# A change to a kernel

A Trainium2 kernel in raw Bass. Each change is traced through the code before it is run; then its result is given, and at the end why.

## The inputs

The reference program's inputs, by name, type and shape:

~~~text
x: float32 [6250, 512]
src: int32 [100000]
dst: int32 [100000]
node_vec1: float32 [6250, 1]
L0_gnn_W1: float32 [512, 8]
L0_gnn_b1: float32 [8]
L0_gnn_gamma: float32 [8]
L0_gnn_beta: float32 [8]
L0_gnn_W2: float32 [8, 512]
L0_gnn_b2: float32 [512]
L0_ffn_w_gate: float32 [1408, 512]
L0_ffn_w_up: float32 [1408, 512]
L0_ffn_w_down: float32 [512, 1408]
L1_gnn_alpha: float32 []
L1_gnn_W: float32 [512, 512]
L1_gnn_b: float32 [512]
L1_ffn_switch_w: float32 [16, 512]
L1_ffn_switch_b: float32 [16]
L1_ffn_expert_w: float32 [16, 512, 512]
L1_ffn_expert_b: float32 [16, 512]
~~~

## The kernel

This version passes the check below. Parts that the changes do not touch are left out, as marked.

~~~python
import concourse.bass as bass
from concourse import mybir
from contextlib import ExitStack
F32 = mybir.dt.float32
F32R = mybir.dt.float32r
BF16 = mybir.dt.bfloat16
F16 = mybir.dt.float16
I32 = mybir.dt.int32
I16 = mybir.dt.int16
U32 = mybir.dt.uint32
ALU = mybir.AluOpType
ACT = mybir.ActivationFunctionType
AX = mybir.AxisListType.X
ds = bass.ds
P = 128
N = 6250
D = 512
DK = D // P
NT = -(-N // P)
LAST = N - (NT - 1) * P
G = 7
E = 100000
EB = 7
EP = 112
C = EB * EP
U = 20
# ... lines 27 to 34 left out
Q = 7
# ... lines 36 to 44 left out
AHEAD = 3
# ... lines 46 to 50 left out
HT = -(-NT // 2)
# ... lines 52 to 56 left out
DX = max(CX, CN * Q)
RING = 4
BY_R = -(-(1 << 16) // RING)
assert all(n * BY_R >> 16 == n // RING for n in range(256))
LANDING = 4
# ... lines 62 to 67 stand in the diff
F = 1408
FB = F // P
NX = 16
CAP = int(1.2 * N / NX)
ET = -(-CAP // P)
XW = D + 4
FIRST = 64
EPS = 1e-5
# ... lines 76 to 78 left out
class Steps:
    def __init__(self, eng, sem):
        self.eng, self.sem, self.n, self.i, self.per = eng, sem, 0, None, 0
    def body(self, i, per, first=0):
# ... lines 83 to 86 left out
    def step(self, ins):
        ins.then_inc(self.sem, 1)
        if self.i is None:
            self.n += 1
            self.eng.wait_ge(self.sem, self.n)
        else:
            self.k += 1
            self.eng.wait_ge(self.sem, self.i * self.per + (self.start + self.k))
def bc(ap, shape):
    return ap.to_broadcast(list(shape))
def wait_alone(eng, sem, value, fence):
    eng.wait_ge(sem, value)
    eng.sem_inc(fence, 1)
def gather_units(nc, pool, table, srcT, msg, landed, msg_ready, first=0):
    def arrived(u):
        pool.wait_ge(landed[u % 2], ((u - first) // 2 + 1) * V * 16)
        pool.sem_inc(msg_ready, V // VS)
    for u in range(first, CV):
        for c in range(u * V, (u + 1) * V):
            nc.gpsimd.indirect_dma_start(msg[:, c, :], None, table,
                                         bass.IndirectOffsetOnAxis(ap=srcT[:, c:c + 1], axis=0)).then_inc(landed[u % 2], 16)
# ... lines 108 to 118 left out
    both = eng.value_load(ranges[0:1, ds(t, 1)], min_val=UNITS, max_val=(CU + 1) * UNITS + C - 1)
# ... lines 120 to 124 left out
def build_unit(nc, dve, c0, units, units_done, dstT, first, numbers, rel, onehot, msg, rest, mstage, split, related, ready, used, msg_ready):
    with dve.Fori(0, units) as b:
# ... lines 127 to 131 left out
        nc.vector.tensor_copy(hi, msg[:, at, :]).then_inc(split, 1)
# ... lines 133 to 140 left out
        full = (P, U // 2, P, 2)
# ... lines 142 to 148 left out
    both = nc.s_assert_within(eng.snap(ahead), UNITS, (CU + 1) * UNITS + C - 1, skip_runtime_bounds_check_because="checked when it was loaded")
# ... lines 150 to 152 left out
def build_units_beside(nc, dve, t, ahead, units_done, room, ranges, numbers, rel, pairs, related, ready, used):
    c0, units = range_loaded(nc, dve, ahead)
    dve.reg_mov(room, 1)
    with dve.Fori(0, units):
# ... lines 157 to 159 left out
        full = (P, U // 2, P, 2)
# ... lines 161 to 204 left out
        last = nc.tensor.matmul(acc[j * HX:(j + 1) * HX, :], zerob[:], identb[:], start=False, stop=True)
    return last
GROUPS = ((0, 1, 2, 3), (4, 5, 6))
def groups(loop, part):
    def run(steps, body, g):
        ks = GROUPS[g]
        for step, j in steps:
# ... lines 212 to 215 left out
    first = {(FB - 1, 0.5): [(part.prepare, 0)], (FB - 1, 2): [(part.build, 0)]}
# ... lines 217 to 274 left out
class Part:
    def __init__(self, gate=nothing, up=nothing, low=nothing, down=nothing, prepare=nothing, build=nothing, sums=nothing, layer1=nothing,
                 stats=nothing, scale=nothing, norm=nothing, turn=nothing, residual=nothing, stats_rows=nothing, scale_rows=nothing,
# ... lines 278 to 280 left out
        self.prepare = prepare
        self.build, self.sums, self.layer1 = build, sums, layer1
# ... lines 283 to 289 stand in the diff
            return ctx.enter_context(nc.sbuf_tensor(name, shape, dt))
        def pb(ctx, name, shape, dt):
            return ctx.enter_context(nc.psum_tensor(name, shape, dt))
        stage_sems = []
        def sem(name):
            stage_sems.append(nc.alloc_semaphore(name=name))
            return stage_sems[-1]
# ... lines 297 to 300 left out
        def dram(name, shape, dt):
            return nc.dram_tensor(name, shape, dt, kind="Internal").ap()
# ... lines 303 to 313 left out
        ident = sb(whole, "ident", [P, P], F32)
        identb = sb(whole, "identb", [P, P], BF16)
        iota = sb(whole, "iota", [P, P], F32)
        srcT = sb(whole, "srcT", [P, C], I32)
        dstT = sb(whole, "dstT", [P, DX], I16)
# ... lines 319 to 331 left out
        lanes4 = sb(convs, "lanes4", [P, 4], F32)
        scaling = sb(convs, "scaling", [P, 2], F32)
# ... lines 334 to 354 stand in the diff
            pres = sb(ctx, "pres", [EP, 3, EB, NT], F32)
            cid = sb(ctx, "cid", [EP, 2, EB], F32)
            span = sb(ctx, "span", [EP, 2, NT], F32)
# ... lines 358 to 375 stand in the diff
            top = sb(ctx, "top_a", [P, 2], F32)
            bits = sb(ctx, "bits", [1, 4], I32)
            one = sb(ctx, "one", [1, P], F32)
            lane = sb(ctx, "lane_a", [P, 2], I32)
            HU = 14
            HG = C // (G * HU)
            HB = 4
# ... lines 383 to 416 stand in the diff
                sp.dma_start(extremes.rearrange("m (p b) -> p m b", p=EP), mm[:]).then_inc(s["ext_out"], 16)
                sp.wait_ge(s["ranges"], 1)
                sp.dma_start(lasts, row[0:1, 0, :]).then_inc(s["ext_out"], 16)
                sp.wait_ge(s["lows"], 1)
                sp.dma_start(lo_rows.rearrange("(p c) q -> p (c q)", p=EP), low_b[:]).then_inc(s["ext_out"], 16)
                sp.wait_ge(s["highs"], 1)
                sp.dma_start(hi_rows.rearrange("(p c) q -> p (c q)", p=EP), high_b[:]).then_inc(s["ext_out"], 16)
                sp.wait_ge(s["ext_out"], 64)
                sp.wait_ge(s["hid1"], 1)
                sp.dma_start(hid1_rows.rearrange("(p t) f -> p t f", t=NT), packed[:]).then_inc(s["stored"], 16)
                sp.wait_ge(s["stored"], 16)
# ... lines 428 to 439 stand in the diff
                               allow_small_or_imprecise_dtypes=True)
                nc.gpsimd.iota(cid[:, 1, :], [[-1, EB]], base=1000, channel_multiplier=-EB,
                               allow_small_or_imprecise_dtypes=True)
# ... lines 443 to 450 stand in the diff
                nc.gpsimd.memset(lanes4[:, 2:3], 1.0)
                nc.gpsimd.iota(lanes4[:, 0:1], [[0, 1]], base=0, channel_multiplier=-1, allow_small_or_imprecise_dtypes=True)
                nc.gpsimd.iota(lanes4[:, 3:4], [[0, 1]], base=P, channel_multiplier=1, allow_small_or_imprecise_dtypes=True)
                own.step(nc.gpsimd.memset(outside4[:], 0.0))
                for c in range(4):
                    own.step(nc.gpsimd.affine_select(out=outside4[:, c], in_=outside4[:, c], compare_op=ALU.not_equal, fill=OUTSIDE, base=c * HQ,
                                                     pattern=[[0, H], [1, HT]], channel_multiplier=-1))
                pool.sem_inc(s["lanes"], 1)
# ... lines 459 to 488 stand in the diff
                        dve.wait_ge(s["hist_used"], n - HB + 1)
                    lo_pairs, hi_pairs = (ids_[:, n * HU:(n + 1) * HU].rearrange("p (g j) -> p g j", j=2).unsqueeze(2) for ids_ in (lo_b, hi_b))
                    nc.vector.tensor_tensor(ol[:, n % HB], bc(number2[:].unsqueeze(1), (P, HP, P, 2)), bc(lo_pairs, (P, HP, P, 2)),
                                            ALU.is_equal).then_inc(s["ol"], 1)
# ... lines 493 to 498 stand in the diff
                    own.step(nc.vector.tensor_reduce(mm[:, 1, :], hi_f[:], AX, ALU.max))
                def spans():
                    full = (EP, EB, NT)
                    tiles = bc(iota[0:EP, 0:NT].unsqueeze(1), full)
                    own.step(nc.vector.tensor_tensor(pres[:, 0], bc(mm[:, 0, :].unsqueeze(2), full), tiles, ALU.is_le))
                    own.step(nc.vector.tensor_tensor(pres[:, 1], bc(mm[:, 1, :].unsqueeze(2), full), tiles, ALU.is_ge))
# ... lines 505 to 508 left out
                    dve.sem_inc(s["span"], 1)
                def span_rows():
                    dve.wait_ge(s["span_ps"], 1)
                    nc.vector.tensor_reduce(spanr[:], pL[0][0:2 * NT, 0:EP], AX, ALU.max).then_inc(s["spanr"], 1)
                def tile_ranges():
                    dve.wait_ge(s["row_ps"], 1)
# ... lines 515 to 522 left out
                    own.step(nc.vector.tensor_single_scalar(rowi[0:1, 1, :], rowi[0:1, 0, :], 16, ALU.arith_shift_right))
                    own.step(nc.vector.tensor_copy(r[5], rowi[0:1, 1, :]))
                    own.step(nc.vector.scalar_tensor_tensor(r[4], r[5], float(UNITS), r[2], ALU.mult, ALU.add))
                    own.step(nc.vector.memset(ranges[0:1, NT:NT + 1], UNITS))
# ... lines 527 to 584 stand in the diff
                dve.wait_ge(s["top_ps"], 1)
# ... lines 586 to 595 stand in the diff
                own.step(nc.vector.tensor_tensor(packed[:, :, H:H2], scaled1[:], packed[:, :, 0:H], ALU.subtract))
                dve.sem_inc(s["hid1"], 1)
                fill_table(nc, table1, packed)
                own.step(nc.vector.tensor_scalar_max(invdeg[:], pD[:, 0:NT], 1.0))
                own.step(nc.vector.reciprocal(invdeg[:], invdeg[:]))
# ... lines 601 to 675 stand in the diff
                    n = i * HG + m
                    pe.wait_ge(s["ol"], n + 1)
                    pe.wait_ge(s["oh"], n + 1)
# ... lines 679 to 696 stand in the diff
        ffn = whole.enter_context(ExitStack())
        wgu_hi = sb(ffn, "wgu_hi", [P, 2 * FB, DK, P], F32R)
# ... lines 699 to 703 left out
        s = {n: sem("b_" + n) for n in (
            "numbered ext_in small_in wq signs ps hi lo_done dve msg onehot used agg var std hid2 stored halves "
            "tail picked d_wq d_signs d_ps d_hi d_lo d_out evens odds besides prod reduced far related staged fetched pool tables".split())}
        w_in = sem("b_w_in")
        wd_in = sem("b_wd_in")
        lo_in = [sem(f"b_lo_in{j}") for j in range(LP)]
        hi_in = [sem(f"b_hi_in{j}") for j in range(2)]
        landed = [sem(f"b_landed{h}") for h in range(2)]
        with ExitStack() as ctx:
# ... lines 713 to 716 left out
            var = sb(ctx, "bvar", [P, NT], F32)
            rstd = sb(ctx, "rstd", [P, NT], F32)
            nw = sb(ctx, "bnw", [P, NT], F32)
# ... lines 720 to 728 left out
            numbers = number2[:]
# ... lines 730 to 766 left out
            def _(sp):
# ... lines 768 to 803 left out
                for g in range(M):
# ... lines 805 to 808 left out
                    for back in (0, 5):
                        kind, i = piece_at(g, back)
# ... lines 811 to 830 left out
            def _(dve):
                own = Steps(dve, s["dve"])
                def quantize(size, sign, q, n, signs, done):
                    full = (P, n, P)
                    total, scale, half = (sc[:, j, 0:n] for j in range(3))
# ... lines 836 to 890 left out
                for g in range(M):
# ... lines 892 to 896 left out
                    for back in (5, 3, 0):
                        kind, i = piece_at(g, back)
# ... lines 899 to 916 left out
                lists = ext[0:1].rearrange("a m (u q) -> a m u q", q=Q)
# ... lines 918 to 960 left out
                full = (P, NT, H)
# ... lines 962 to 968 left out
                own.step(nc.vector.tensor_reduce(mean[:], agg[:], AX, ALU.add))
                own.step(nc.vector.tensor_scalar_mul(mean[:], mean[:], 1.0 / H))
                tt(agg[:], agg[:], per_node(mean), ALU.subtract)
# ... lines 972 to 978 stand in the diff
                tt(agg[:], agg[:], gamma_, ALU.mult)
# ... lines 980 to 988 left out
            def _(act):
# ... lines 990 to 1005 left out
                def down(i, m):
# ... lines 1007 to 1010 left out
                    nc.scalar.copy(wdT[:, 0, g, :], pW[:, m % 2, 0:g.stop - g.start, :]).then_inc(s["d_hi"], 1)
                def low(p):
# ... lines 1013 to 1015 left out
                    nc.scalar.activation(far[:], lo8[:, p % LP, :], ACT.Abs, bias=lanes4[:, 0:1]).then_inc(s["far"], 1)
# ... lines 1017 to 1019 left out
                    nc.scalar.activation(los[:, p % LP, 0, :], far[:], ACT.Relu, bias=lanes4[:, 2:3], scale=-1.0).then_inc(s["evens"], 1)
                def high(q):
# ... lines 1022 to 1024 left out
                    nc.scalar.activation(beside[:, q % 2, :], hi4[:, q % 2, :], ACT.Abs, bias=lanes4[:, 1:2]).then_inc(s["besides"], 1)
                def upper_half(q):
                    act.wait_ge(s["reduced"], (q + 1) * MB)
                    nc.scalar.copy(msg[:, q * 4 * MB:(q + 1) * 4 * MB, 0:H], picked[:, q % 2]).then_inc(s["halves"], 1)
# ... lines 1029 to 1035 left out
                for g in range(M):
# ... lines 1037 to 1042 left out
                    for back in (4, 1):
                        kind, i = piece_at(g, back)
# ... lines 1045 to 1067 left out
            def _(pe):
                def products(g):
# ... lines 1070 to 1074 left out
                    for k in range(4):
                        into = pG[g % AHEAD][:, k // 2, k % 2 * H * HT:(k % 2 + 1) * H * HT]
# ... lines 1077 to 1103 left out
                for g in range(M):
                    for back in (4, 1):
                        kind, i = piece_at(g, back)
# ... lines 1107 to 1130 left out
        x_in = [sem(f"c_x_in{k}") for k in range(G)]
# ... lines 1132 to 1134 left out
        with ExitStack() as ctx:
# ... lines 1136 to 1138 left out
            xn = sb(ctx, "xn", [P, 2, D], F32)
            turned = ExitStack()
            xT = [sb(turned, f"xT{g}", [P, 2, DK, len(ks) * P], F32R) for g, ks in enumerate(GROUPS)]
# ... lines 1142 to 1303 left out
                def layer1(i, k, j):
                    T = i * G + k
                    if opens(i, k):
                        wait_alone(pe, s["aggT"], T + 1, s["fence_pe"])
                    elif j == 0:
                        wait_alone(pe, s["aggT"], T + len(GROUPS[int(k >= 4)]), s["fence_pe"])
                    else:
                        wait_alone(pe, s["relu"], T, s["fence_pe"])
                    nc.tensor.matmul(layer_at(i, k), aggT[:, j, :], w2b[:], start=True, stop=True).then_inc(s["conv"], 1)
                def turn(i, k, j):
                    T = i * G + k
                    wait_alone(pe, s["xn"], T + 1, s["fence_pe"])
                    if not opens(i, k):
                        wait_alone(pe, s["xT_lo"], T + 1, s["fence_pe"])
                    into = turn_at(i, k)
                    for c in range(DK):
                        last = nc.tensor.transpose(into[:, c, :], xn[:, j % 2, c * P:(c + 1) * P], ident[:])
                    last.then_inc(s["xT_ps"], 1)
# ... lines 1322 to 1383 left out
                def layer1(i, k, j):
                    T = i * G + k
                    act.wait_ge(s["conv"], T + 1)
                    if j >= 2:
                        act.wait_ge(s["x1"], T - 1)
                    elif not (isinstance(i, int) and i == 0 and k < 4):
                        act.wait_ge(s["row_lo"], T - j - (2 if k < 4 else 3))
                    nc.scalar.activation(xn[:, j % 2, :], layer_at(i, k), ACT.Relu, scale=dinv[:, ds(T, 1)]).then_inc(s["relu"], 1)
# ... lines 1392 to 1395 left out
                def norm(i, k, j):
                    T, g = i * G + k, int(k >= 4)
                    act.wait_ge(s["rs"], i * 2 + (g + 1))
                    if j >= 2:
                        act.wait_ge(s["xT_ps"], T - 1)
                    nc.scalar.activation(xn[:, j % 2, :], xr[:, k, :], ACT.Identity, bias=rs[:, 0, j, 1:2],
                                         scale=rs[:, 0, j, 0:1]).then_inc(s["xn"], 1)
                def turn(i, k, j):
                    T, g = i * G + k, int(k >= 4)
                    act.wait_ge(s["xT_ps"], T + 1)
                    nc.scalar.copy(xT[g][:, 0, :, j * P:(j + 1) * P], turn_at(i, k)).then_inc(s["xT_hi"], 1)
# ... lines 1407 to 1477 left out
                    build_unit(nc, dve, *at_tile.pop(0), units_done, dstT, first_id[:], numbers, rel, pairs, msg, mrest, mstage, s["split"], s["related"], s["onehot"], s["used"], s["msg"])
                    own.step(nc.vector.tensor_scalar_add(first_id[:], first_id[:], float(P)))
                def layer1(i, k, j):
                    T = i * G + k
                    if isinstance(i, int) and i == 0:
                        dve.wait_ge(s["small_in"], SMALL_IN)
                    dve.wait_ge(s["relu"], T + 1)
                    dve.wait_ge(x_in[k], (i + 1) * 16)
                    nc.vector.scalar_tensor_tensor(xr[:, k, :], xn[:, j % 2, :], nv[:, ds(T, 1)], xr[:, k, :],
                                                   ALU.mult, ALU.add).then_inc(s["x1"], 1)
# ... lines 1488 to 1511 left out
                def turn(i, k, j):
                    T, g = i * G + k, int(k >= 4)
                    dve.wait_ge(s["xT_hi"], T + 1)
                    nc.vector.tensor_tensor(xT[g][:, 1, :, j * P:(j + 1) * P], turn_at(i, k),
                                            xT[g][:, 0, :, j * P:(j + 1) * P].bitcast(F32), ALU.subtract).then_inc(s["xT_lo"], 1)
# ... lines 1517 to 1573 left out
        with ExitStack() as ctx:
# ... lines 1575 to 1607 left out
            st = sb(ctx, "dst", [P, G, 6], F32)
# ... lines 1609 to 1615 left out
            top = sb(ctx, "top", [P, G], F32)
# ... lines 1617 to 1619 left out
            base = sb(ctx, "base", [P, G + 1, NX], F32)
# ... lines 1621 to 1777 left out
                def load(i, k):
                    T = i * G + k
                    wait_alone(sp, s["x3"], T + (FREE - 1), s["fence_sp"])
                    sp.dma_start(res[:, third_of(k), :], x2_rows[ds(T * P, P), :]).then_inc(s["loads"], 16)
                    wait_alone(sp, s["loads"], T * 16 + 16, s["loaded"])
# ... lines 1783 to 1891 left out
                def turn(i, k):
                    T = i * G + k
                    wait_alone(pe, s["xf"], T + 1, s["fence_pe"])
                    two = isinstance(i, int) and i == G - 1 and k > 0
                    wait_alone(pe, s["xT"], T + FREE - int(two), s["fence_pe"])
                    into, _ = turned_rows(i, k)
                    for c in range(DK):
                        last = nc.tensor.transpose(into[:, c, :], xf[:, k % 2, c * P:(c + 1) * P], ident[:])
                    last.then_inc(s["xT_ps"], 1)
# ... lines 1901 to 1971 left out
                act.sem_inc(s["cleared"], 1)
# ... lines 1973 to 1993 left out
                def norm(i, k):
                    T = i * G + k
                    act.wait_ge(s["rs"], i + 1)
                    wait_alone(act, s["xT_ps"], T + before(k), s["fence_act"])
                    nc.scalar.activation(xf[:, k % 2, :], agg_at(T), ACT.Identity, bias=scales_at(i)[:, 1, k:k + 1],
                                         scale=scales_at(i)[:, 0, k:k + 1]).then_inc(s["xf"], 1)
                def turn(i, k):
                    T = i * G + k
                    act.wait_ge(s["xT_ps"], T + (1 + FREE))
                    two = isinstance(i, int) and i == G - 1 and k > 0
                    act.wait_ge(s["logits"], T + FREE - int(two))
                    turned, into = turned_rows(i, k)
                    nc.scalar.copy(into, turned[:]).then_inc(s["xT"], 1)
# ... lines 2007 to 2080 left out
            def _(dve):
# ... lines 2082 to 2147 left out
                def stats(i, _):
# ... lines 2149 to 2153 left out
                    dve.sem_inc(s["var"], 1)
                def scales(i, _):
                    wait_alone(dve, s["std"], i + 1, s["fence_dve"])
                    rs = scales_at(i)
                    newton(nc, own, rs[:, 0, :], var[:], nw[:])
                    own.step(nc.vector.scalar_tensor_tensor(rs[:, 1, :], mv[:, :, 0], -1.0, rs[:, 0, :], ALU.mult, ALU.mult))
                    dve.sem_inc(s["rs"], 1)
                full = (P, G, NX)
# ... lines 2162 to 2200 left out
                def place_token(i, _):
                    rs, fin = scales_at(i), finish_at(i)
# ... lines 2203 to 2282 left out
def newton(nc, own, r, v, t):
    own.step(nc.vector.reciprocal(r, r))
    own.step(nc.vector.tensor_mul(t, v, r))
    own.step(nc.vector.tensor_mul(t, t, r))
    own.step(nc.vector.tensor_scalar(t, t, -0.5, 1.5, ALU.mult, ALU.add))
    own.step(nc.vector.tensor_mul(r, r, t))
def scale_of(nc, own, top, bits):
    e, both = bits[0:1, 0:1], bits[0:1, 2:4]
# ... lines 2291 to 2301 left out
def split3(nc, own, out3, val, rest):
    parts = [out3[:, 0:NT, j * H:(j + 1) * H] for j in range(3)]
    r = [rest[:, j, :].rearrange("p (t f) -> p t f", f=H) for j in range(2)]
    own.step(nc.vector.tensor_copy(parts[0], val[:]))
    own.step(nc.vector.tensor_tensor(r[0], val[:], parts[0], ALU.subtract))
# ... lines 2307 to 2312 stand in the diff
        'L1_ffn_switch_w', 'L1_ffn_switch_b', 'L1_ffn_expert_w', 'L1_ffn_expert_b']
def kernel(**inputs):
    import numpy as np
    import concourse.bacc as bacc
    from concourse.bass_utils import run_bass_kernel_spmd
    nc = bacc.Bacc("TRN2", target_bir_lowering=False, num_devices=1)
# ... lines 2319 to 2329 stand in the diff
    return r.results[0]["out_0"]
~~~

## The check

Each version is built for the chip and then run in the instruction-level simulator with its race detector on. The run must end, and the outputs must be finite and agree with the reference within bounds. A version can fail by a data race, a semaphore race, a deadlock, NaN or inf, wrong values, a read of memory that it has not written, or a refusal by the build. The simulator fills memory that was never written with NaN and refuses most reads of bytes that still belong to an earlier tile. The race detector takes semaphore waits and drains, with what follows from them, as order. Queue order serves between TensorE's matmuls and transposes, except in the row-tile case below; on another engine it does not order a compute instruction's write after an earlier compute instruction's read, whatever the distance. It also counts as data races, when nothing orders them, two engines on one PSUM bank and 32-partition quadrant, reads included; two matmuls from different row tiles of one tiling mode into one bank and quadrant; and two Pool instructions in which different Q7 cores both read or both write the same 16 partitions, the cores being counted from each operand's start partition. A wait on an engine's compute instruction covers its earlier compute instructions. Most reads of SBUF or PSUM bytes last written under another tensor's name are refused, padding included.

## Change 1, to the kernel above

~~~diff
--- before.py
+++ after.py
@@ -62,6 +62,7 @@
 FAR = NT * P
 CLEARED = 29
 H = 8
+H1 = H + 1
 H2 = 2 * H
 H3 = 3 * H
 HX = 32
@@ -283,7 +284,7 @@
         self.stats, self.scale, self.norm, self.turn = stats, scale, norm, turn
         self.residual, self.stats_rows, self.scale_rows, self.rows = residual, stats_rows, scale_rows, rows
         self.enter, self.leave = enter, leave
-def program(nc, x, src, dst, node_vec, W1, b1, gamma, beta, W2, b2, w_gate, w_up, w_down,
+def program(nc, x, xT, src, srcs_turned, dst, dsts_turned, node_vec, W1, b1, gamma, beta, W2, b2, w_gate, w_up, w_down,
             alpha, WgT, bg, switch_wT, switch_b, expert_wT, expert_b, out):
     with ExitStack() as whole:
         def sb(ctx, name, shape, dt):
@@ -334,21 +335,21 @@
         number2 = sb(convs, "number2", [P, P, 2], BF16)
         degroot = sb(convs, "degroot", [P, NT], F32)
         s = {n: sem("a_" + n) for n in (
-            "ext_out const cleared src_in dst_in w1_in stats xn xT_ps xT h_ps h_used "
-            "dve lists_f lists_ps lists_used lo_hi ol oh hist_used hist "
-            "span var std degs degs_std span_ps spanr row_ps ranges lows highs numbers pool hid1 stored lanes top top_ps scale scale_ps ".split())}
+            "ext_out const src_in dst_in src_t dst_t w1_in h_ps h_used squared colsum halves "
+            "dve ol oh hist_used hist span var std degs degs_std span_ps spanr row_ps ranges lows highs numbers pool hid1 stored lanes "
+            "top top_ps scale scale_ps ".split())}
         x_in = [[sem(f"a_x_in{j}_{k}") for k in range(G)] for j in range(2)]
+        xT_in = [sem(f"a_xT_in{j}") for j in range(2)]
         with ExitStack() as ctx:
             src_em = sb(ctx, "src_em", [EP, EB * P], I32)
             dst_em = sb(ctx, "dst_em", [EP, EB * P], I32)
-            src_f = sb(ctx, "src_f", [EP, EB * P], F32)
-            dst_f = sb(ctx, "dst_f", [EP, EB * P], F32)
             hi_i = sb(ctx, "hi_i", [EP, EB * P], I32)
-            row_i = sb(ctx, "row_i", [EP, EB * P], I32)
             low_b = sb(ctx, "low_b", [EP, EB * P], BF16)
             high_b = sb(ctx, "high_b", [EP, EB * P], BF16)
             hi_f = sb(ctx, "hi_f", [EP, EB, P], F32)
-            lohi_i = sb(ctx, "lohi_i", [P, 3, C], I32)
+            dst_i = sb(ctx, "dst_i", [P, C], I32)
+            src_i = sb(ctx, "src_i", [P, C], I32)
+            lohi_i = sb(ctx, "lohi_i", [P, 2, C], I32)
             lo_b = sb(ctx, "lo_b", [P, C], BF16)
             hi_b = sb(ctx, "hi_b", [P, C], BF16)
             mm = sb(ctx, "mm", [EP, 2, EB], F32)
@@ -358,18 +359,18 @@
             spanr = sb(ctx, "spanr", [2 * NT, 1], F32)
             row = sb(ctx, "row", [1, 8, NT], F32)
             rowi = sb(ctx, "rowi", [1, 3, NT], I32)
-            w1 = sb(ctx, "w1", [P, DK, H], F32)
+            w1 = sb(ctx, "w1", [P, DK, H1], F32)
+            ones = sb(ctx, "ones", [P, P], F32)
             xt = sb(ctx, "xt", [P, 2, G, D], F32)
-            st = sb(ctx, "st", [P, G, 6], F32)
-            sig = sb(ctx, "sig", [P, 8], F32)
+            xTt = sb(ctx, "xTt", [P, 2, DK, G * P], F32)
+            square = sb(ctx, "square", [P, 2, D], BF16)
+            squares = sb(ctx, "squares", [P, NT], F32)
             zeros = sb(ctx, "azeros", [P, NT], BF16)
-            var = sb(ctx, "var", [P, 2, G], F32)
-            nw = sb(ctx, "nw", [P, G], F32)
+            var = sb(ctx, "var", [P, NT], F32)
+            rstd = sb(ctx, "rstd_a", [P, NT], F32)
             degs = sb(ctx, "degs", [P, NT], F32)
             nwd = sb(ctx, "nwd", [P, NT], F32)
-            mv = sb(ctx, "mv", [P, 2, G, 2], F32)
-            rs = sb(ctx, "rs", [P, 2, G, 2], F32)
-            xT = sb(ctx, "xT", [P, 2, D], F32)
+            hraw = sb(ctx, "hraw", [P, NT, H1], F32)
             h1 = sb(ctx, "h1", [P, NT, H], F32)
             packed = sb(ctx, "packed", [P, NT, H2], F16)
             scaled1 = sb(ctx, "scaled1", [P, NT, H], F32)
@@ -383,34 +384,38 @@
             HP = HU // 2
             ol = sb(ctx, "ol", [P, HB, HP, P, 2], BF16)
             oh = sb(ctx, "oh", [P, HB, HP, NT, 2], BF16)
-            pT = [pb(ctx, f"pT{i}", [P, D], F32) for i in range(2)]
-            pH = pb(ctx, "pH", [P, 512], F32)
+            pH = [pb(ctx, f"pH{i}", [P, 512], F32) for i in range(2)]
             pD = pb(ctx, "pD", [P, 512], F32)
             pL = [pb(ctx, f"pL{i}", [P, 512], F32) for i in range(2)]
-            LISTS = [(lst, b, min(b + 4, EB)) for lst in range(2) for b in (0, 4)]
+            pC = pb(ctx, "pC1", [P, 512], F32)
             block = ctx.enter_context(nc.Block())
             def hidden_at(i):
-                return pH[:, i % 2 * 64:i % 2 * 64 + G * H]
+                return pH[i % 2][:, 0:G * H1]
             @block.sync
             def _(sp):
-                full = (EP - 1) * EB * P
-                EA = 96
-                lists = ((dst, dst_em, "dst_in"), (src, src_em, "src_in"))
-                for lst, em, done in lists:
-                    sp.dma_start(em[0:EA, :], lst[0:EA * EB * P].rearrange("(p c) -> p c", p=EA)).then_inc(s[done], 16)
-                sp.wait_ge(s["cleared"], 2)
-                for lst, em, done in lists:
-                    sp.dma_start(em[EA:EP - 1, :], lst[EA * EB * P:full].rearrange("(p c) -> p c", p=EP - 1 - EA)).then_inc(s[done], 16)
-                    sp.dma_start(em[EP - 1:EP, 0:E - full], lst[full:E].rearrange("(p c) -> p c", p=1)).then_inc(s[done], 16)
+                def load_turned(i):
+                    if i >= 2:
+                        sp.wait_ge(s["h_ps"], (i - 1) * G)
+                    n = min(N - i * G * P, G * P)
+                    sp.dma_start(xTt[:, i % 2, :, 0:n], xT.rearrange("(c p) n -> p c n", p=P)[:, :, i * G * P:i * G * P + n]).then_inc(xT_in[i % 2], 16)
                 def load(i, k):
                     if i >= 2:
-                        sp.wait_ge(s["xT_ps"], (i - 2) * G + k + 1)
+                        sp.wait_ge(s["squared"], (i - 2) * G + k + 1)
                     rows = LAST if i * G + k == NT - 1 else P
                     sp.dma_start(xt[0:rows, i % 2, k, :], x[(i * G + k) * P:(i * G + k) * P + rows, :]).then_inc(x_in[i % 2][k], 16)
+                sp.dma_start(dst_i[:], dsts_turned).then_inc(s["dst_t"], 16)
+                sp.dma_start(dst_em[:], dst.rearrange("(p c) -> p c", p=EP)).then_inc(s["dst_in"], 16)
+                sp.dma_start(w1[:, :, 0:H], W1.rearrange("(k p) h -> p k h", p=P)).then_inc(s["w1_in"], 16)
+                load_turned(0)
+                sp.dma_start(src_i[:], srcs_turned).then_inc(s["src_t"], 16)
+                sp.dma_start(src_em[:], src.rearrange("(p c) -> p c", p=EP)).then_inc(s["src_in"], 16)
                 for k in range(G):
                     load(0, k)
-                sp.dma_start(w1[:], W1.rearrange("(k p) h -> p k h", p=P)).then_inc(s["w1_in"], 16)
-                for i in range(1, G):
+                load_turned(1)
+                for k in range(G):
+                    load(1, k)
+                for i in range(2, G):
+                    load_turned(i)
                     for k in range(G):
                         load(i, k)
                 sp.wait_ge(s["span"], 1)
@@ -428,12 +433,16 @@
             @block.gpsimd
             def _(pool):
                 own = Steps(pool, s["pool"])
+                nc.gpsimd.iota(number2[:], [[1, P], [0, 2]], base=0, channel_multiplier=0,
+                               allow_small_or_imprecise_dtypes=True).then_inc(s["numbers"], 1)
                 own.step(nc.gpsimd.memset(ident[:], 0.0))
                 own.step(nc.gpsimd.affine_select(out=ident[:], in_=ident[:], compare_op=ALU.not_equal, fill=1.0,
                                                  base=0, pattern=[[-1, P]], channel_multiplier=1))
                 nc.gpsimd.tensor_copy(identb[:], ident[:])
+                nc.gpsimd.memset(zeros[:], 0.0)
+                nc.gpsimd.memset(w1[:, :, H:H1], -1.0 / D)
+                nc.gpsimd.memset(ones[:], 1.0).then_inc(s["const"], 1)
                 nc.gpsimd.memset(zerob[:], 0.0)
-                nc.gpsimd.memset(zeros[:], 0.0)
                 nc.gpsimd.iota(iota[:], [[1, P]], base=0, channel_multiplier=0,
                                allow_small_or_imprecise_dtypes=True)
                 nc.gpsimd.iota(cid[:, 0, :], [[1, EB]], base=1, channel_multiplier=EB,
@@ -443,8 +452,6 @@
                 nc.gpsimd.iota(firsts[:], [[-P, NT]], base=0, channel_multiplier=0, allow_small_or_imprecise_dtypes=True)
                 nc.gpsimd.memset(own3[:], 0.0)
                 nc.gpsimd.memset(dstT[:, C:DX], FAR).then_inc(s["const"], 1)
-                nc.gpsimd.iota(number2[:], [[1, P], [0, 2]], base=0, channel_multiplier=0,
-                               allow_small_or_imprecise_dtypes=True).then_inc(s["numbers"], 1)
                 nc.gpsimd.iota(lane[:, 0:1], [[0, 1]], base=0, channel_multiplier=1)
                 nc.gpsimd.memset(one[:], 1.0)
                 nc.gpsimd.memset(table1[:], 0.0)
@@ -459,30 +466,6 @@
             @block.vector
             def _(dve):
                 own = Steps(dve, s["dve"])
-                def statistics(i, ks):
-                    for k in ks:
-                        dve.wait_ge(x_in[i % 2][k], (i // 2 + 1) * 16)
-                        last = nc.vector.bn_stats(st[:, k, :], xt[:, i % 2, k, :])
-                    own.step(last)
-                def variance(i):
-                    if i >= 2:
-                        dve.wait_ge(s["xn"], (i - 1) * G)
-                    for k in range(G):
-                        last = nc.vector.bn_aggr(mv[:, i % 2, k, :], st[:, k, :])
-                    own.step(last)
-                    own.step(nc.vector.tensor_scalar_add(var[:, i % 2], mv[:, i % 2, :, 1], EPS))
-                    dve.sem_inc(s["var"], 1)
-                def scales(i):
-                    dve.wait_ge(s["std"], i + 1)
-                    newton(nc, own, rs[:, i % 2, :, 0], var[:, i % 2], nw[:])
-                    nc.vector.scalar_tensor_tensor(rs[:, i % 2, :, 1], mv[:, i % 2, :, 0], -1.0, rs[:, i % 2, :, 0],
-                                                   ALU.mult, ALU.mult).then_inc(s["stats"], 1)
-                def turned_list(j):
-                    lst, b0, b1 = LISTS[j]
-                    into = (dstT, srcT)[lst][:, 0:C].rearrange("q (p b) -> q b p", b=EB)
-                    dve.wait_ge(s["lists_ps"], j + 1)
-                    nc.vector.tensor_copy(into[:, b0:b1, :], pL[j % 2][:, 0:(b1 - b0) * EP].rearrange("q (b p) -> q b p", p=EP)
-                                          ).then_inc(s["lists_used"], 1)
                 def histogram(i, m):
                     n = i * HG + m
                     if n >= HB:
@@ -493,6 +476,7 @@
                     nc.vector.tensor_tensor(oh[:, n % HB], bc(number2[:, 0:NT].unsqueeze(1), (P, HP, NT, 2)), bc(hi_pairs, (P, HP, NT, 2)),
                                             ALU.is_equal).then_inc(s["oh"], 1)
                 def extreme_tiles():
+                    dve.wait_ge(s["dst_in"], 16)
                     own.step(nc.vector.tensor_single_scalar(hi_i[:], dst_em[:], 7, ALU.arith_shift_right))
                     own.step(nc.vector.tensor_copy(hi_f[:].rearrange("p a b -> p (a b)"), hi_i[:]))
                     own.step(nc.vector.tensor_reduce(mm[:, 0, :], hi_f[:], AX, ALU.min))
@@ -527,58 +511,46 @@
                     own.step(nc.vector.tensor_copy(ranges[0:1, 0:NT], r[4]))
                     dve.sem_inc(s["ranges"], 1)
                 def source_rows():
-                    dve.wait_ge(s["src_in"], 48)
-                    own.step(nc.vector.tensor_single_scalar(hi_i[:], src_em[:], 7, ALU.arith_shift_right))
-                    own.step(nc.vector.tensor_single_scalar(row_i[:], src_em[:], P - 1, ALU.bitwise_and))
-                    nc.vector.scalar_tensor_tensor(src_f[:], row_i[:], float(NT), hi_i[:], ALU.mult, ALU.add).then_inc(s["lists_f"], 1)
+                    dve.wait_ge(s["src_t"], 16)
+                    nc.vector.tensor_single_scalar(lohi_i[:, 0, :], src_i[:], P - 1, ALU.bitwise_and)
+                    own.step(nc.vector.tensor_single_scalar(lohi_i[:, 1, :], src_i[:], 7, ALU.arith_shift_right))
+                    own.step(nc.vector.scalar_tensor_tensor(srcT[:], lohi_i[:, 0, :], float(NT), lohi_i[:, 1, :], ALU.mult, ALU.add))
                 def low_ids():
+                    dve.wait_ge(s["src_in"], 16)
                     own.step(nc.vector.tensor_single_scalar(hi_i[:], src_em[:], 2 * P - 1, ALU.bitwise_and))
                     own.step(nc.vector.tensor_copy(low_b[:], hi_i[:]))
                     dve.sem_inc(s["lows"], 1)
                     own.step(nc.vector.tensor_single_scalar(hi_i[:], src_em[:], 8, ALU.arith_shift_right))
                     own.step(nc.vector.tensor_copy(high_b[:], hi_i[:]))
                     dve.sem_inc(s["highs"], 1)
-                first = {1: extreme_tiles, 2: lambda: turned_list(2), 3: lambda: turned_list(3), 4: spans, 6: span_rows, 7: tile_ranges}
-                nc.vector.memset(dst_em[96:EP, :], FAR).then_inc(s["cleared"], 1)
-                nc.vector.memset(src_em[96:EP, :], 0).then_inc(s["cleared"], 1)
-                dve.wait_ge(s["const"], 1)
-                dve.wait_ge(s["cleared"], 2)
-                dve.wait_ge(s["dst_in"], 48)
-                nc.vector.tensor_copy(dst_f[:], dst_em[:]).then_inc(s["lists_f"], 1)
-                turned_list(0)
-                turned_list(1)
-                dve.wait_ge(s["lists_used"], 2)
-                own.step(nc.vector.tensor_copy(lohi_i[:, 0, :], dstT[:, 0:C]))
-                own.step(nc.vector.tensor_single_scalar(lohi_i[:, 1, :], lohi_i[:, 0, :], P - 1, ALU.bitwise_and))
-                own.step(nc.vector.tensor_single_scalar(lohi_i[:, 2, :], lohi_i[:, 0, :], 7, ALU.arith_shift_right))
-                own.step(nc.vector.tensor_copy(lo_b[:], lohi_i[:, 1, :]))
-                own.step(nc.vector.tensor_copy(hi_b[:], lohi_i[:, 2, :]))
+                def normalized():
+                    full = (P, NT, H)
+                    dve.wait_ge(s["squared"], NT)
+                    own.step(nc.vector.tensor_scalar(var[:], squares[:], 1.0 / D, EPS, ALU.mult, ALU.add))
+                    dve.sem_inc(s["var"], 1)
+                    dve.wait_ge(s["h_used"], G)
+                    dve.wait_ge(s["colsum"], 1)
+                    own.step(nc.vector.tensor_tensor(h1[:], bc(hraw[:, :, H:H1], full), bc(pC[:, 0:H].unsqueeze(1), full), ALU.mult))
+                    own.step(nc.vector.tensor_tensor(h1[:], hraw[:, :, 0:H], h1[:], ALU.add))
+                    dve.wait_ge(s["std"], 1)
+                    newton(nc, own, rstd[:], var[:], nwd[:])
+                    own.step(nc.vector.tensor_tensor(h1[:], h1[:], bc(rstd[:].unsqueeze(2), full), ALU.mult))
+                    nc.vector.tensor_reduce(top[:, 0:1], h1[:].rearrange("p t f -> p (t f)"), AX, ALU.max, apply_absolute_value=True).then_inc(s["top"], 1)
+                first = {1: source_rows, 2: extreme_tiles, 3: spans, 5: span_rows, 6: tile_ranges, 7: low_ids}
+                dve.wait_ge(s["dst_t"], 16)
+                nc.vector.tensor_single_scalar(lohi_i[:, 0, :], dst_i[:], P - 1, ALU.bitwise_and)
+                own.step(nc.vector.tensor_single_scalar(lohi_i[:, 1, :], dst_i[:], 7, ALU.arith_shift_right))
+                nc.vector.tensor_copy(lo_b[:], lohi_i[:, 0, :])
+                own.step(nc.vector.tensor_copy(hi_b[:], lohi_i[:, 1, :]))
                 dve.wait_ge(s["numbers"], 1)
-                dve.sem_inc(s["lo_hi"], 1)
-                statistics(0, range(G))
-                variance(0)
+                dve.wait_ge(s["const"], 2)
                 for i in range(G):
                     for m in range(HG):
                         histogram(i, m)
-                        if i == 0 and m == 0:
-                            scales(0)
-                            source_rows()
                         if i == 0 and m in first:
                             first[m]()
-                        if i == 1 and m == 0:
-                            low_ids()
-                        if i + 1 < G:
-                            if m < 4:
-                                statistics(i + 1, range(2 * m, min(2 * m + 2, G)))
-                            if m == 4:
-                                variance(i + 1)
-                            if m == 6:
-                                scales(i + 1)
-                dve.wait_ge(s["hist"], 1)
-                own.step(nc.vector.tensor_scalar_add(degs[:], pD[:, 0:NT], 1.0))
-                dve.sem_inc(s["degs"], 1)
-                dve.wait_ge(s["h_used"], G)
-                nc.vector.tensor_reduce(top[:, 0:1], h1[:].rearrange("p t f -> p (t f)"), AX, ALU.max, apply_absolute_value=True).then_inc(s["top"], 1)
+                        if i == G - 1 and m == HG - 3:
+                            normalized()
                 dve.wait_ge(s["lanes"], 1)
                 own.step(nc.vector.tensor_single_scalar(lane[:, 1:2], lane[:, 0:1], HQ - 1, ALU.bitwise_and))
                 own.step(nc.vector.tensor_scalar_mul(lanes4[:, 1:2], lane[:, 1:2], -1.0))
@@ -586,10 +558,13 @@
                 own.step(nc.vector.tensor_reduce(top[0:1, 1:2], pL[0][0:1, 0:P], AX, ALU.max))
                 scale_of(nc, own, top[0:1, 1:2].bitcast(I32), bits)
                 dve.sem_inc(s["scale"], 1)
+                dve.wait_ge(s["hist"], 1)
+                own.step(nc.vector.tensor_scalar_add(degs[:], pD[:, 0:NT], 1.0))
+                dve.sem_inc(s["degs"], 1)
+                dve.wait_ge(s["scale_ps"], 1)
+                own.step(nc.vector.tensor_copy(scaling[:], pL[1][:, 0:2]))
                 dve.wait_ge(s["degs_std"], 1)
                 newton(nc, own, dinv[:], degs[:], nwd[:])
-                dve.wait_ge(s["scale_ps"], 1)
-                own.step(nc.vector.tensor_copy(scaling[:], pL[1][:, 0:2]))
                 own.step(nc.vector.tensor_tensor(hid[:], h1[:], bc(dinv[:].unsqueeze(2), (P, NT, H)), ALU.mult))
                 own.step(nc.vector.tensor_scalar(scaled1[:], hid[:], scaling[:, 0:1], None, ALU.mult))
                 own.step(nc.vector.tensor_copy(packed[:, :, 0:H], scaled1[:]))
@@ -601,75 +576,47 @@
                 own.step(nc.vector.tensor_mul(degroot[:], degs[:], dinv[:]))
             @block.scalar
             def _(act):
-                def std(i):
-                    act.wait_ge(s["var"], i + 1)
-                    nc.scalar.activation(rs[:, i % 2, :, 0], var[:, i % 2], ACT.Sqrt).then_inc(s["std"], 1)
-                def norm(i, k):
-                    act.wait_ge(s["stats"], i + 1)
-                    nc.scalar.activation(xt[:, i % 2, k, :], xt[:, i % 2, k, :], ACT.Identity,
-                                         bias=rs[:, i % 2, k, 1:2], scale=rs[:, i % 2, k, 0:1]).then_inc(s["xn"], 1)
-                std(0)
+                act.wait_ge(s["dst_t"], 16)
+                nc.scalar.copy(dstT[:, 0:C], dst_i[:])
                 for i in range(G):
-                    if i == 0:
-                        norm(0, 0)
-                        norm(0, 1)
+                    act.wait_ge(s["h_ps"], i * G + G)
+                    nc.scalar.copy(hraw[:, i * G:(i + 1) * G, :].rearrange("p a b -> p (a b)"), hidden_at(i)).then_inc(s["h_used"], 1)
+                    act.wait_ge(s["h_used"], i + 1)
                     for k in range(G):
                         T = i * G + k
-                        act.wait_ge(s["xT_ps"], T + 1)
+                        act.wait_ge(x_in[i % 2][k], (i // 2 + 1) * 16)
                         if T >= 2:
-                            act.wait_ge(s["h_ps"], T - 1)
-                        nc.scalar.copy(xT[:, T % 2, :], pT[T % 2][:]).then_inc(s["xT"], 1)
-                        if k + 2 < G:
-                            norm(i, k + 2)
-                        elif i + 1 < G:
-                            norm(i + 1, k + 2 - G)
-                        if k == 3 and i + 1 < G:
-                            std(i + 1)
-                    act.wait_ge(s["h_ps"], i * G + G)
-                    nc.scalar.copy(h1[:, i * G:(i + 1) * G, :].rearrange("p a b -> p (a b)"), hidden_at(i)).then_inc(s["h_used"], 1)
+                            act.wait_ge(s["squared"], T - 1)
+                        nc.scalar.activation(square[:, T % 2, :], xt[:, i % 2, k, :], ACT.Square, bias=hraw[:, T, H:H1],
+                                             accum_out=squares[:, T:T + 1]).then_inc(s["squared"], 1)
+                act.wait_ge(s["var"], 1)
+                nc.scalar.activation(rstd[:], var[:], ACT.Sqrt).then_inc(s["std"], 1)
                 act.wait_ge(s["degs"], 1)
                 nc.scalar.activation(dinv[:], degs[:], ACT.Sqrt).then_inc(s["degs_std"], 1)
             @block.tensor
             def _(pe):
                 pe.wait_ge(s["const"], 1)
-                def turn_list(j):
-                    lst, b0, b1 = LISTS[j]
-                    pe.wait_ge(s["lists_f"], lst + 1)
-                    if j >= 2:
-                        pe.wait_ge(s["lists_used"], j - 1)
-                    for b in range(b0, b1):
-                        last = nc.tensor.transpose(pL[j % 2][:, (b - b0) * EP:(b - b0 + 1) * EP],
-                                                   (dst_f, src_f)[lst][:, b * P:(b + 1) * P], ident[0:EP, 0:EP])
-                    last.then_inc(s["lists_ps"], 1)
-                for j in range(4):
-                    turn_list(j) if j < 2 else None
                 nc.tensor.matmul(pD[:, 0:NT], identb[:], zeros[:], start=True, stop=False)
                 def spans():
                     pe.wait_ge(s["span"], 1)
-                    pe.wait_ge(s["lists_used"], 4)
                     nc.tensor.transpose(pL[0][0:2 * NT, 0:EP], span[:].rearrange("p a b -> p (a b)"),
                                         ident[0:EP, 0:EP]).then_inc(s["span_ps"], 1)
                 def span_row():
                     pe.wait_ge(s["spanr"], 1)
                     nc.tensor.transpose(pL[1][0:1, 0:2 * NT], spanr[:], ident[0:2 * NT, 0:2 * NT]).then_inc(s["row_ps"], 1)
-                first = {1: lambda: turn_list(2), 2: lambda: turn_list(3), 4: spans, 6: span_row}
-                def turn(i, k):
-                    T = i * G + k
-                    pe.wait_ge(s["xn"], T + 1)
-                    if T >= 2:
-                        pe.wait_ge(s["xT"], T - 1)
+                def columns():
+                    pe.wait_ge(s["w1_in"], 16)
                     for c in range(DK):
-                        last = nc.tensor.transpose(pT[T % 2][:, c * P:(c + 1) * P], xt[:, i % 2, k, c * P:(c + 1) * P], ident[:])
-                    last.then_inc(s["xT_ps"], 1)
+                        last = nc.tensor.matmul(pC[:, 0:H], ones[:], w1[:, c, 0:H], start=(c == 0), stop=(c == DK - 1))
+                    last.then_inc(s["colsum"], 1)
+                first = {0: columns, 3: spans, 5: span_row}
                 def layer1(i, k):
-                    T = i * G + k
-                    if k == 0 and i >= 2:
-                        pe.wait_ge(s["h_used"], i - 1)
-                    if T == 0:
-                        pe.wait_ge(s["w1_in"], 16)
-                    pe.wait_ge(s["xT"], T + 1)
+                    if k == 0:
+                        pe.wait_ge(xT_in[i % 2], (i // 2 + 1) * 16)
+                        if i >= 2:
+                            pe.wait_ge(s["h_used"], i - 1)
                     for c in range(DK):
-                        last = nc.tensor.matmul(hidden_at(i)[:, k * H:(k + 1) * H], xT[:, T % 2, c * P:(c + 1) * P], w1[:, c, :],
+                        last = nc.tensor.matmul(hidden_at(i)[:, k * H1:(k + 1) * H1], xTt[:, i % 2, c, k * P:(k + 1) * P], w1[:, c, :],
                                                 start=(c == 0), stop=(c == DK - 1))
                     last.then_inc(s["h_ps"], 1)
                 def histogram(i, m):
@@ -679,18 +626,26 @@
                     for c in range(HU):
                         last = nc.tensor.matmul(pD[:, 0:NT], ol[:, n % HB, c // 2, :, c % 2], oh[:, n % HB, c // 2, :, c % 2], start=False, stop=False)
                     last.then_inc(s["hist_used"], 1)
+                def top_row():
+                    pe.wait_ge(s["top"], 1)
+                    nc.tensor.transpose(pL[0][0:1, 0:P], top[:, 0:1], ident[:]).then_inc(s["top_ps"], 1)
                 for i in range(G):
                     for m in range(HG):
+                        if i == G - 1 and m == HG - 1:
+                            top_row()
                         histogram(i, m)
                         if i == 0 and m in first:
                             first[m]()
-                        if m < G:
-                            turn(i, m)
-                        if m > 0:
-                            layer1(i, m - 1)
+                        if i == 0 and 3 <= m < HG - 1:
+                            layer1(0, m - 3)
+                        if i == 0 and m == HG - 1:
+                            for k in range(HG - 4, G):
+                                layer1(0, k)
+                        if i > 0 and m < G - 1:
+                            layer1(i, m)
+                        if i > 0 and m == (HG - 3 if i == G - 1 else G - 1):
+                            layer1(i, G - 1)
                 nc.tensor.matmul(pD[:, 0:NT], identb[:], zeros[:], start=False, stop=True).then_inc(s["hist"], 1)
-                pe.wait_ge(s["top"], 1)
-                nc.tensor.transpose(pL[0][0:1, 0:P], top[:, 0:1], ident[:]).then_inc(s["top_ps"], 1)
                 pe.wait_ge(s["lanes"], 1)
                 pe.wait_ge(s["scale"], 1)
                 nc.tensor.matmul(pL[1][:, 0:2], one[:], bits[0:1, 2:4].bitcast(F32), start=True, stop=True).then_inc(s["scale_ps"], 1)
@@ -972,7 +927,7 @@
                 tt(sq, agg[:], agg[:], ALU.mult)
                 own.step(nc.vector.tensor_reduce(var[:], sq, AX, ALU.add))
                 own.step(nc.vector.tensor_scalar(var[:], var[:], 1.0 / H, EPS, ALU.mult, ALU.add))
-                nc.vector.memset(sig[:], 0.0).then_inc(s["var"], 1)
+                dve.sem_inc(s["var"], 1)
                 dve.wait_ge(s["std"], 1)
                 newton(nc, own, rstd[:], var[:], nw[:])
                 tt(agg[:], agg[:], per_node(rstd), ALU.mult)
@@ -2307,6 +2262,7 @@
     own.step(nc.vector.tensor_copy(parts[1], r[0]))
     own.step(nc.vector.tensor_tensor(r[1], r[0], parts[1], ALU.subtract))
     own.step(nc.vector.tensor_copy(parts[2], r[1]))
+FILLED = {'src': 0, 'dst': FAR}
 TURNED = {'L1_gnn_W': (1, 0), 'L1_ffn_switch_w': (1, 0), 'L1_ffn_expert_w': (0, 2, 1)}
 _INS = ['x', 'src', 'dst', 'node_vec1', 'L0_gnn_W1', 'L0_gnn_b1', 'L0_gnn_gamma', 'L0_gnn_beta', 'L0_gnn_W2',
         'L0_gnn_b2', 'L0_ffn_w_gate', 'L0_ffn_w_up', 'L0_ffn_w_down', 'L1_gnn_alpha', 'L1_gnn_W', 'L1_gnn_b',
@@ -2319,11 +2275,19 @@
     arrays, args = {}, []
     for name in _INS:
         a = np.asarray(inputs[name])
+        if name in FILLED:
+            a = np.concatenate([a, np.full(C * P - E, FILLED[name], a.dtype)])
         a = np.ascontiguousarray(np.transpose(a, TURNED[name]) if name in TURNED else a)
         if a.ndim == 0:
             a = a.reshape(1)
-        arrays[f"in_{name}"] = a
-        args.append(nc.dram_tensor(f"in_{name}", a.shape, mybir.dt.from_np(a.dtype), kind="ExternalInput").ap())
+        laid = {f"in_{name}": a}
+        if name == "x":
+            laid["in_x_turned"] = np.ascontiguousarray(a.T)
+        if name in FILLED:
+            laid[f"in_{name}_turned"] = np.ascontiguousarray(a.reshape(C, P).T)
+        for key, b in laid.items():
+            arrays[key] = b
+            args.append(nc.dram_tensor(key, b.shape, mybir.dt.from_np(b.dtype), kind="ExternalInput").ap())
     args.append(nc.dram_tensor("out_0", (N, D), F32, kind="ExternalOutput").ap())
     program(nc, *args)
     r = run_bass_kernel_spmd(nc, [arrays], core_ids=[0])
~~~

### Trace

1. The diff in order.
- `H1 = 9`; `program` takes `xT`, `srcs_turned`, `dsts_turned`.
- Semaphores: `cleared`, `stats`, `xn`, `xT_ps`, `xT`, `lists_*` and `lo_hi` go from stage a; `src_t`, `dst_t`, `squared`, `colsum`, `halves`, `xT_in` arrive.
- SBUF: `src_f`, `dst_f`, `row_i`, `st`, `sig`, `nw`, `mv`, `rs`, `xT` go; `dst_i`, `src_i`, `ones`, `xTt`, `square`, `squares`, `rstd_a`, `hraw` arrive.
- PSUM: `pT` pair and one `pH` become two `pH` banks and `pC1`.
- SP: new loads. Pool: constants reordered, `const` raised twice.
- Vector, Scalar, Tensor: the new flow. Stage b: `memset(sig)` becomes `dve.sem_inc`.
- Host: padded and turned inputs.

2. Host shapes. C = 784, so C*P = 100352 and 352 entries are appended: `src` 0, `dst` FAR = 49*128 = 6272. `a.reshape(C, P).T` gives [128, 784], matching `dst_i` and `src_i`. `dst.rearrange("(p c) -> p c", p=EP)` gives [112, 896], matching `dst_em`. Chunk c = p*EB+b agrees with the old `"q (p b) -> q b p"`. The args are appended x, x_turned, src, src_turned, dst, dst_turned, in the signature's order.

3. Space. New bytes per partition: `xTt` 2*4*896*4 = 28672, `ones` 512, `square` 2048, `hraw` 1764, `dst_i`+`src_i` 6272, `lohi_i` down by 3136. Removed: `src_f`, `dst_f`, `row_i` 10752, `xT` 4096, plus small ones. Net growth is about 21 KB. Known members: `xt` 28672, `xTt` 28672, `ol` 4*7*256*2 = 14336, `oh` 5488, em arrays and halves about 18 KB; with the rest about 128 KB plus the part held by `whole` and `convs`, partly unseen. The total cannot be formed. PSUM: pH 2, pD, pL 2, pC = 6 banks, as before (2+1+1+2).

4. Does any reader see unwritten `xTt`? In group 6, n = min(6250-5376, 896) = 874, so columns 874..895 of slot 0 are not loaded. Slot 0 was filled fully by groups 0, 2 and 4, so `layer1(6, 6)` reads finite stale values there. For `xt`, LAST = 106 rows, slot 0 again written by earlier groups. The stale tail rows give h1 for nodes beyond N: hraw comes from group 4's x and `squares` uses matching stale `xt` rows. Group 4's same token occupies both: column 874 of group 4 is k=6, row 106, the same as row 106 of `xt[:,0,6]`. Their statistics are therefore consistent.

5. Stage order of loads against readers. `load_turned(i)` waits `h_ps` >= (i-1)*G: for i=2, 7, which is group 0's last matmul, the slot's reader. For i=6, 35 covers group 4. `load(i,k)` waits `squared` >= (i-2)*G+k+1, exactly that tile's Square. `xT_in[i%2]` at (i//2+1)*16: load i+2 is issued only after group i's matmuls, so one load per semaphore is in flight. `x_in[j][k]` likewise.

6. Is there an SP cycle? SP at `load_turned(2)` needs h_ps 7; group 0's layer1 runs on PE at m = 3..7, needing `w1_in`, `const`, and `xT_in[0]`. HG = 784/98 = 8. `load(2,k)` needs squared k+1, from ACT, which needs h_ps 7 and x_in. All loads for groups 0, 1 precede. SP then waits `span` only after all loads, with `load(6,6)` needing squared 35. PE for i=1: layer1(1,m) needs xT_in[1] 16. For i=2: h_used 1. No cycle: DVE's first phase waits on PE `span_ps` and `row_ps`.

7. DVE and PE on `first`. DVE: 3 spans, 5 `span_rows` waits `span_ps`, 6 `tile_ranges` waits `row_ps`. PE: after histogram(0,3) waits `span`, raised on DVE after histogram m=3. DVE's histogram 4 waits `hist_used` 1, already met; m=5 waits hist_used 2. Then `span_rows` needs PE's spans after histogram 3; fine. PE's span_row at 5 needs `spanr`, from DVE at 5. `layer1(0,0)` at m=3 waits only on the load. Closed.

8. End phase. DVE's `normalized` runs at i=6, m=5 after its histogram 53 (n = 6*8+5). It needs `squared` 49, `h_used` 7. PE at i=6: layer1(6,m) for m=0..5, and layer1(6,6) at m=HG-3=5, after histogram(6,5), which DVE has already emitted. ACT then copies and squares. `top_row` on PE at m=7 precedes histogram(6,7) and waits `top`, produced inside `normalized`, before DVE's histogram 6. DVE's later histograms 54 and 55 wait hist_used 51, 52: already done. No cycle. At m=5 both `m < G-1` (5<6) and the equality fire: k=5 then 6, each once. For i in 1..5, m=6 fires k=6. Group 0: m=3..6 gives k 0..3, m=7 gives k 4..6.

9. PSUM banks. `hidden_at(i)` alternates two banks; PE writes group i after `h_used` >= i-1, the copy of group i-2. ACT reads after the group's seven. Each of the 9-column accumulations closes before the next starts, so the bank-wide bit clear costs nothing. `pC` is written once, then read after `colsum`. `top_row` writes `pL[0]`: DVE's prior `spanr` reduction; PE waited `spanr` in span_row. `pL[1]` scale matmul follows `scale`, after tile_ranges. `pD` is read after `hist`.

10. Are the constants ordered? `const` 1 now follows `own.step` ident, identb, zeros, the w1 column and `ones`; a wait on an engine's compute instruction covers its earlier compute instructions. PE waits 1. The DMA to `w1[:, :, 0:H]` and the memset of column H touch disjoint bytes, and layer1 after `columns` has both; `columns` runs at i=0, m=0. DVE waits `const` 2 for `iota` and `cid`. But `const` has two increments from Pool only, in order.

11. Removed waits. `zerob` moved after `const` 1, yet PE uses it later, in another stage. Does ACT's `bias=lanes4` need anything? Later stage. `top_row` transposes `top[:, 0:1]` with ident, const 1.

12. DVE races without steps. `lohi_i[:, 0]` is written without a step, then `lohi_i[:, 1]` stepped: the wait covers the earlier. `lo_b` unstepped, `hi_b` stepped likewise. `source_rows` rewrites `lohi_i` after the step following `lo_b`'s read. `extreme_tiles` writes `hi_i`; `low_ids` rewrites after stepped reads. Is the new `srcT` write I32 from fp32 arithmetic? Below 6272+, exact. `dstT` I16 from ACT: 6272 fits, exact, and [:, 0:C] is disjoint from the Pool memset of C:DX.

13. Mathematics. hraw column 8 = -mean; Square(x - mean) accumulates 512 terms, /D + EPS is the variance. h = x·W − mean·colsum, times rstd. `square` BF16 is scrap; `squares` is F32 `accum_out`. ACT waits `h_used` i+1 before reading the bias. `square` slot T%2 waits T-1. The accumulator output passes `squared`.

14. `normalized`'s in-place h1: each is stepped. `newton(rstd, var, nwd)` is stepped; `nwd` later reused after steps. The `var` name in stage a is `var`, stage b's `bvar`; `rstd` differs. Stage b's `s["var"]` sem_inc follows a stepped write, so ACT sees complete data; no other `var` increment is printed there. `sig` has no printed reader left. `dve.wait_ge(s["top_ps"], 1)` follows as before.

15. Stage a's `degs_std`: ACT waits `degs`, raised after `scale`; PE's `scale_ps` follows `hist`. `scaling` is copied before `degs_std`. No mutual wait.

16. The riskiest new access is the stale tail of group 6, closed by groups 0 to 4 having filled both slots. The SBUF sum stays open, because `whole` and `convs` are partly unseen. The forecast is a pass.

Verdict before the run: it passes the check (chance of passing: 77 in 100).

### Result

The version passed the check. It also gave the right result on a Trainium2 chip.

## Why change 1 passed

A near version failed with a data race:

~~~text
PsumBankConflict: PSUM bank conflict (core 0): Activation READ(pH) and the earlier PE WRITE(pH) both use PSUM bank 0, partitions 0-31, and nothing orders them: the earlier instruction is PE instruction #165 and engine Activation is only synchronized with PE instructions through #147.
Prior Instruction I-897 :  PE Matmult out=[dt.float32@pH_set+64:[[512, 128], [1, 9]]] in=[dt.float32@w1_set+27:[[36, 128], [1, 9]], dt.float32@xTt_set+6272:[[7168, 128], [1, 128]]] start_tensor_calc=False stop_tensor_calc=True tile_size=(128, 128) tile_position=(0, 0)  update:S[a_h_ps]++1
[cut]
~~~

From that version to this one:

~~~diff
--- before.py
+++ after.py
@@ -385,5 +385,5 @@
             ol = sb(ctx, "ol", [P, HB, HP, P, 2], BF16)
             oh = sb(ctx, "oh", [P, HB, HP, NT, 2], BF16)
-            pH = pb(ctx, "pH", [P, 512], F32)
+            pH = [pb(ctx, f"pH{i}", [P, 512], F32) for i in range(2)]
             pD = pb(ctx, "pD", [P, 512], F32)
             pL = [pb(ctx, f"pL{i}", [P, 512], F32) for i in range(2)]
@@ -391,5 +391,5 @@
             block = ctx.enter_context(nc.Block())
             def hidden_at(i):
-                return pH[:, i % 2 * 64:i % 2 * 64 + G * H1]
+                return pH[i % 2][:, 0:G * H1]
             @block.sync
             def _(sp):
@@ -642,6 +642,8 @@
                             for k in range(HG - 4, G):
                                 layer1(0, k)
-                        if i > 0 and m < G:
+                        if i > 0 and m < G - 1:
                             layer1(i, m)
+                        if i > 0 and m == (HG - 3 if i == G - 1 else G - 1):
+                            layer1(i, G - 1)
                 nc.tensor.matmul(pD[:, 0:NT], identb[:], zeros[:], start=False, stop=True).then_inc(s["hist"], 1)
                 pe.wait_ge(s["lanes"], 1)
~~~

The easiest break was ACT's copy of one group of hidden sums while PE begins the next. `layer1` waits `h_used` only for `i >= 2`, so group 1 starts with nothing ordering it after the copy of group 0. What keeps this right is `pH = [pb(ctx, f"pH{i}", [P, 512], F32) for i in range(2)]` with `return pH[i % 2][:, 0:G * H1]`: neighbouring groups use different banks, and `h_used >= i-1` covers the copy of group i-2.

The near version put both groups in one `pH`, 64 columns apart. Its message names that pair: output offset 64 is group parity 1, k=0; `xTt` offset 6272 = 3584 + 3*896 is slot 1, c=3. Counting PE's tensor instructions gives 147 through group 0's last `layer1`, then 14 histogram matmuls and 4 more: #165, so i=1.

The deciding rule is in the check and in the Trainium skill's PSUM page: two engines on one bank and quadrant collide even on disjoint columns, raising `PSUM_COLLISION` on the chip. The near version on a chip was not run.

The kernel before the change also had one `pH`. There `pe.wait_ge(s["xT"], T + 1)` protected it, because ACT emitted the previous group's `h1` copy before the new group's first `xT` copy. This change removes that wait.

The trace in hindsight. Step 9 decided the case: `hidden_at(i)` "alternates two banks" and `h_used` >= i-1 covers the copy of group i-2. It did not spell out that group 1 has no `h_used` wait and is safe by the bank alone, and step 16 ranked the stale tail of group 6 as riskier. Recounted: 874 loaded columns, `squared` 35 and 49, `hist_used` 51 and 52, and about 21 KB of growth all hold. The pass settles the SBUF total that step 3 left open. The later-stage uses in step 11 rest partly on left-out lines.

To carry over. When a change removes the wait that kept one engine's PSUM read ahead of another engine's next write, check whether the two regions share a bank and quadrant; disjoint columns of one bank do not separate them.
